# A change to a kernel

A Trainium2 kernel in Tile. Each change is traced through the code before it is run; then its result is given, and at the end why.

## The inputs

From the reference program:

~~~python
kernel_name = 'mk_adj_preln_d2_adj_512_86c548'
def setup_inputs(seed: int = 0):
    np.random.seed(seed)
    _w = jnp.asarray
    def _rec_inputs():
        import jax
        import jax.numpy as jnp
        _gk = jax.random.key(seed)
        x = -0.0003929 + 0.9999 * jax.random.normal(jax.random.fold_in(_gk, 1), (32, 512, 512), jnp.float32)
        _w = (1.0 + jnp.arange(512, dtype=jnp.float32)) ** -0.5
        _w = _w / _w.mean()
        _pij = jnp.clip(0.0078125 * _w[:, None] * _w[None, :], 0.0, 1.0)
        _a = jax.random.uniform(jax.random.fold_in(_gk, 2), (512, 512)) < _pij
        _a = jnp.logical_or(_a, jnp.eye(512, dtype=bool))
        _af = _a.astype(jnp.float32)
        _af = _af * jax.random.uniform(jax.random.fold_in(_gk, 3), (512, 512), jnp.float32, 0.05, 1)
        adj = _af
        return x, adj
    x, adj = _rec_inputs()
    def _L0_gnn_setup():
        import jax, jax.numpy as jnp
        import numpy as np
        B, N, D, O = (8, 4096, 512, 512)
        key = jax.random.key(seed)
        k1, k2, k3, k4 = jax.random.split(key, 4)
        x = jax.random.normal(k1, (B, N, D), dtype=jnp.float32)
        adj = jax.random.uniform(k2, (N, N), dtype=jnp.float32)
        weight = jax.random.normal(k3, (D, O), dtype=jnp.float32) * 0.02
        bias = jax.random.normal(k4, (O,), dtype=jnp.float32) * 0.02
        return {'x': x, 'adj': adj, 'weight': weight, 'bias': bias}
    _L0_gnn_all = _L0_gnn_setup()
    _L0_gnn_in = {k: v for k, v in _L0_gnn_all.items() if k in ('weight', 'bias', )}
    del _L0_gnn_all
    def _L1_gnn_setup():
        import jax, jax.numpy as jnp
        import numpy as np
        B, N, D, H = (4, 2048, 512, 8)
        HD = D // H
        key = jax.random.key(seed)
        ks = jax.random.split(key, 10)
        x = jax.random.normal(ks[0], (B, N, D), dtype=jnp.float32)
        adj = (jax.random.uniform(ks[1], (N, N)) < 0.1).astype(jnp.float32)
        s = 1.0 / np.sqrt(D)
        Wq = jax.random.normal(ks[2], (D, D), dtype=jnp.float32) * s
        Wk = jax.random.normal(ks[3], (D, D), dtype=jnp.float32) * s
        Wv = jax.random.normal(ks[4], (D, D), dtype=jnp.float32) * s
        Wo = jax.random.normal(ks[5], (D, D), dtype=jnp.float32) * s
        bq = jnp.zeros((D,), jnp.float32)
        bk = jnp.zeros((D,), jnp.float32)
        bv = jnp.zeros((D,), jnp.float32)
        bo = jnp.zeros((D,), jnp.float32)
        return {'x': x, 'adj': adj, 'Wq': Wq, 'bq': bq, 'Wk': Wk, 'bk': bk, 'Wv': Wv, 'bv': bv, 'Wo': Wo, 'bo': bo}
    _L1_gnn_all = _L1_gnn_setup()
    _L1_gnn_in = {k: v for k, v in _L1_gnn_all.items() if k in ('Wq', 'bq', 'Wk', 'bk', 'Wv', 'bv', 'Wo', 'bo', )}
    del _L1_gnn_all
    return {
        "x": x,
        "adj": adj,
        "L0_gnn_weight": _L0_gnn_in["weight"],
        "L0_gnn_bias": _L0_gnn_in["bias"],
        "L1_gnn_Wq": _L1_gnn_in["Wq"],
        "L1_gnn_bq": _L1_gnn_in["bq"],
        "L1_gnn_Wk": _L1_gnn_in["Wk"],
        "L1_gnn_bk": _L1_gnn_in["bk"],
        "L1_gnn_Wv": _L1_gnn_in["Wv"],
        "L1_gnn_bv": _L1_gnn_in["bv"],
        "L1_gnn_Wo": _L1_gnn_in["Wo"],
        "L1_gnn_bo": _L1_gnn_in["bo"],
    }
~~~

## The kernel

This version passes the check below.

~~~python
from contextlib import ExitStack
import concourse.bass as bass
import concourse.tile as tile
from concourse import mybir
from concourse.masks import make_identity
from concourse._compat import with_exitstack
F32 = mybir.dt.float32
I32 = mybir.dt.int32
U32 = mybir.dt.uint32
AF = mybir.ActivationFunctionType
ALU = mybir.AluOpType
AX = mybir.AxisListType
PSUM = bass.MemoryType.PSUM
DRAM = bass.MemoryType.DRAM
P = 128
HD = 64
EPS = 1e-5
NEG = 1e9
ROOM = 336, 384
@with_exitstack
def gnn_two_layers(ctx: ExitStack, tc: tile.TileContext, x, adj, w0, b0, wq, bq, wk, bk, wv, bv, wo, bo, out):
    nc = tc.nc
    B, N, D = x.shape
    C = N // P
    DC = D // P
    keep = ctx.enter_context(tc.tile_pool(name="keep", bufs=1))
    def big(name):
        return keep.tile([P, C, N], F32, name=name)
    xs, hs = [big(f"x{i}") for i in range(5)], [big(f"h0_{i}") for i in range(2)]
    adjT, yT, w0_s, sel, wvo = big("adjT"), big("yT"), big("w0_s"), big("sel"), big("wvo")
    adjT_s, w0_t, wvo_t = (keep.tile([P, 4, 2, N // 2], F32, name=n) for n in ("adjT_s", "w0_t", "wvo_t"))
    wv_s, wo_s = xs[3], xs[4]
    cvo = keep.tile([P, D], F32, name="cvo")
    cvo_c = keep.tile([P, DC], F32, name="cvo_c")
    b0_r = keep.tile([P, D], F32, name="b0_r")
    used = keep.tile([P, C], F32, name="used")
    before = keep.tile([P, C + 1], F32, name="before")
    idx = keep.tile([P, C, 8], U32, name="idx")
    flag = keep.tile([1, 1], I32, name="flag")
    ident = keep.tile([P, P], F32, name="ident")
    ones = keep.tile([P, P], F32, name="ones")
    mhalf = keep.tile([P, C], F32, name="mhalf")
    kept = dict(xs=xs, hs=hs, adjT=adjT, yT=yT, w0_s=w0_s, sel=sel, wv_s=wv_s, wo_s=wo_s, wvo=wvo, adjT_s=adjT_s, w0_t=w0_t,
                wvo_t=wvo_t, cvo=cvo, cvo_c=cvo_c, b0_r=b0_r, used=used, before=before, idx=idx, ident=ident, ones=ones, mhalf=mhalf)
    with ExitStack() as tmp, tc.manual_schedule():
        look = tmp.enter_context(tc.tile_pool(name="look", bufs=1))
        small = tmp.enter_context(tc.tile_pool(name="small0", bufs=4))
        ps_l = tmp.enter_context(tc.tile_pool(name="ps_l", bufs=1, space=PSUM))
        adj_s, mask = (look.tile([P, C, N], F32, name=n) for n in ("adj_s", "mask"))
        part = look.tile([P, D], F32, name="part")
        wt = [look.tile([P, DC, D], F32, name=f"wt{i}") for i in range(2)]
        bt = [look.tile([P, DC], F32, name=f"bt{i}") for i in range(2)]
        bv_c = look.tile([P, DC], F32, name="bv_c")
        wvT = yT
        def rows(w, c, n):
            return w.rearrange("(c p) o -> p c o", p=P)[:, c:c + n, :]
        for i, (t, w, c) in enumerate([(wv_s, wv, 0)] + [(wo_s, wo, c) for c in range(DC)] +
                                      [(wv_s, wv, c) for c in range(1, DC)]):
            (nc.sync, nc.scalar)[i % 2].dma_start(t[:, c:c + 1, :], rows(w, c, 1))
        for t, w in ((adj_s, adj), (xs[0], x[0])):
            for c in (0, 2):
                nc.sync.dma_start(t[:, c:c + 2, :], rows(w, c, 2))
        for t, w in [(wt[0], wq), (wt[1], wk), (w0_s, w0)] + [(xs[1], x[1])] * (B > 1):
            nc.sync.dma_start(t, rows(w, 0, C))
        make_identity(nc, ident)
        nc.gpsimd.memset(ones, 1.0)
        nc.gpsimd.memset(mhalf, -0.5)
        for t, v in ((bv_c, bv), (bt[0], bq), (bt[1], bk)):
            nc.gpsimd.dma_start(t, v.rearrange("(c p) -> p c", p=P))
        first = look.tile([P, 1], F32, name="first")
        nc.scalar.activation(first, ones[:, 0:1], AF.Relu)
        def transposed(t, dst):
            pts = [ps_l.tile([P, C, P], F32, name=f"pt{m}") for m in range(C)]
            for c in range(C):
                for m in range(C):
                    nc.tensor.transpose(pts[m][:, c, :], t[:, c, m * P:(m + 1) * P], ident)
                if c % 2 == 1:
                    yield
            for m in range(C):
                nc.scalar.copy(dst[:, m, :], pts[m].rearrange("p c q -> p (c q)"))
            yield
        def turn(i):
            pt = ps_l.tile([P, C, P], F32, name=f"pt{i}")
            for j in range(DC):
                nc.tensor.transpose(pt[:, j, :], wv_s[:, i, j * P:(j + 1) * P], ident)
            (nc.scalar.copy, nc.scalar.copy, nc.vector.tensor_copy, nc.vector.tensor_copy)[i](
                wvT[:, :, i * P:(i + 1) * P], pt)
        def scale(c):
            nc.scalar.activation(mask[:, c, :], adj_s[:, c, :], AF.Copy, bias=-1.0)
            nc.scalar.activation(mask[:, c, :], mask[:, c, :], AF.Copy, scale=NEG)
        norms = [Norm(nc, small, mhalf, xs[0], hs[0], [0, 1]), Norm(nc, small, mhalf, xs[0], hs[0], [2, 3])]
        top = look.tile([P, C, 8], F32, name="top")
        def peaks(c):
            nc.vector.max(top[:, c, :], mask[:, c, :])
            nc.vector.tensor_scalar(sel[:, c, :], mask[:, c, :], top[:, c, 0:1], None, op0=ALU.is_equal)
        def bias_part(j):
            if j == 0:
                nc.vector.tensor_scalar_mul(part, wo_s[:, 0, :], bv_c[:, 0:1])
            else:
                nc.vector.scalar_tensor_tensor(part, wo_s[:, j, :], bv_c[:, j:j + 1], part, op0=ALU.mult, op1=ALU.add)
        flips = transposed(adj_s, adjT)
        idle = ps_l.tile([P, C, P], F32, name="pt3")
        for i in range(14):
            nc.tensor.transpose(idle[:, i % C, :], ident, ident)
        turn(0)
        later = {(0, 2): 1, (1, 0): 2, (1, 2): 3}
        for i in range(DC):
            ps = ps_l.tile([P, D], F32, name="mm", bufs=2)
            for j in range(DC):
                if (i, j) in later:
                    turn(later[i, j])
                nc.tensor.matmul(ps, wvT[:, j, i * P:(i + 1) * P], wo_s[:, j, :], start=(j == 0), stop=(j == DC - 1))
            if i == 0:
                for j in range(DC):
                    bias_part(j)
            if i == 1:
                next(flips)
                peaks(0)
                peaks(1)
            if i == 2:
                next(flips)
                for n in (0, 1):
                    norms[0].stats(n)
                norms[0].power()
                for v, r in ((b0, b0_r), (bo, cvo)):
                    nc.gpsimd.dma_start(r, bass.AP(tensor=v.tensor, offset=v.offset, ap=[[0, P], [1, D]]))
                norms[1].stats(0)
                norms[0].offset()
                norms[1].stats(1)
                norms[1].power()
            nc.scalar.copy(wvo[:, i, :].rearrange("p (c q e) -> p q c e", q=4, c=4),
                           ps.rearrange("p (q c e) -> p q c e", q=4, c=4))
            if i < 2:
                scale(2 * i)
                scale(2 * i + 1)
            if i == 2:
                next(flips)
                norms[0].relu(0)
                norms[0].relu(1)
                peaks(2)
                norms[1].offset()
                peaks(3)
                norms[1].relu(0)
                norms[1].relu(1)
        both = look.tile([P, N], F32, name="both")
        nc.vector.tensor_add(both, sel[:, 0, :], sel[:, 1, :])
        for c in range(2, C):
            nc.vector.tensor_add(both, both, sel[:, c, :])
        gap = look.tile([P, C], F32, name="gap")
        nc.vector.tensor_sub(gap, top[:, :, 0], top[:, :, 1])
        least = look.tile([P, 1], F32, name="least")
        nc.vector.tensor_reduce(least, gap, AX.X, ALU.min)
        for i in range(4):
            sum_b(nc, adjT_s, adjT, i)
        sums = look.tile([P, 4], F32, name="sums")
        few = ps_l.tile([P, 4, C], F32, name="few")
        many = ps_l.tile([P, 4, C], F32, name="many")
        count, need, sure = (look.tile([P, 1], F32, name=n) for n in ("count", "need", "sure"))
        def squares(i):
            nc.scalar.activation(bt[i], bt[i], AF.Square, accum_out=sums[:, 2 * i + 1:2 * i + 2])
            nc.scalar.activation(wt[i], wt[i], AF.Square, accum_out=sums[:, 2 * i:2 * i + 1])
        def decide():
            nc.vector.tensor_reduce(count, many[:, 0, :], AX.X, ALU.add)
            fits = look.tile([P, 1], F32, name="fits")
            nc.vector.tensor_scalar(fits, count, float(ROOM[0]), None, op0=ALU.is_le)
            nc.vector.tensor_scalar(count, count, float(ROOM[1]), fits, op0=ALU.is_le, op1=ALU.add)
            nc.vector.tensor_reduce(need, many[:, 1, :], AX.X, ALU.add)
            nc.vector.tensor_scalar(need, need, 130.0, 1000.0, op0=ALU.mult, op1=ALU.add)
            nc.vector.tensor_tensor(sure, least, need, ALU.is_gt)
            nc.vector.tensor_mul(sure, sure, count)
        for d in range(DC):
            ps = ps_l.tile([P, N], F32, name="mm", bufs=2)
            for m in range(C):
                if d == 2 and m == 1:
                    nc.tensor.matmul(many[:, 0, :], ones, used, start=True, stop=True)
                    nc.tensor.matmul(many[:, 1, :], ones, sums, start=True, stop=True)
                if d == 3 and m == 2:
                    nc.tensor.matmul(few[0:1, 1, 0:1], sure, ones[:, 0:1], start=True, stop=True)
                if d == 3 and m == 0:
                    bias = ps_l.tile([P, D], F32, name="pt0")
                    nc.tensor.matmul(bias, ones, part, start=True, stop=True)
                nc.tensor.matmul(ps, hs[0][:, m, d * P:(d + 1) * P], adjT[:, m, :], start=(m == 0), stop=(m == C - 1))
            if d == 0:
                squares(0)
            nc.scalar.copy(yT[:, d, 0:N // 2 if d == 3 else N], ps[:, 0:N // 2 if d == 3 else N])
            if d == 0:
                squares(1)
                for m in range(C):
                    nc.tensor.matmul(few[:, 0, m:m + 1], both[:, m * P:(m + 1) * P], ones[:, 0:1],
                                     start=True, stop=True)
                if B > 1:
                    norms.append(Norm(nc, small, mhalf, xs[1], hs[1], range(C)))
                    norms[2].stats(0)
                nc.vector.tensor_scalar_min(used, few[:, 0, :], 1.0)
                if B > 1:
                    for c in range(1, C):
                        norms[2].stats(c)
                    norms[2].power()
                for i in range(2):
                    sum_b(nc, w0_t, w0_s, i)
                if B > 1:
                    norms[2].offset()
            if d == 2:
                decide()
                nc.vector.memset(before[:, 0:1], 0.0)
                for m in range(1, C + 1):
                    nc.vector.tensor_add(before[:, m:m + 1], before[:, m - 1:m], many[:, 0, m - 1:m])
                for c in (0, 1):
                    nc.vector.max_index(idx[:, c, :], top[:, c, :], mask[:, c, :])
                for i in range(3):
                    sum_a(nc, wvo_t, wvo, i)
        nc.vector.tensor_copy(flag, few[0:1, 1, 0:1])
        for c in (2, 3):
            nc.vector.max_index(idx[:, c, :], top[:, c, :], mask[:, c, :])
        nc.vector.tensor_copy(yT[:, 3, N // 2:N], ps[:, N // 2:N])
        nc.vector.tensor_add(cvo, bias, cvo)
        nc.vector.tensor_mul(part.rearrange("p (c q e) -> p c q e", q=4, c=4),
                             cvo.rearrange("p (q c e) -> p c q e", q=4, c=4),
                             ident.rearrange("p (q e) -> p q e", q=4).unsqueeze(1).broadcast_to([P, 4, 4, 32]))
        nc.vector.tensor_reduce(cvo_c, part.rearrange("p (c n) -> p c n", c=DC), AX.X, ALU.add)
        if B > 1:
            for c in range(C):
                norms[2].relu(c)
        for c in range(C):
            nc.vector.tensor_add(xs[0][:, c, :], xs[0][:, c, :], b0_r)
    single = nc.values_load(flag[0:1, 0:1])
    with tc.If(single > 2 * P - 1) as cmp:
        single_path(tc, x, wv, bv, wo, bo, out, kept, ROOM[0])
    with cmp.Else():
        with tc.If(single > P - 1) as cmp2:
            single_path(tc, x, wv, bv, wo, bo, out, kept, ROOM[1])
        with cmp2.Else():
            general_path(tc, x, adj, wq, bq, wk, bk, wv, bv, wo, bo, out, kept)
def blk(t, chunks, cols, half=256):
    return t[:, 2 * chunks:2 * chunks + 2, cols * half:(cols + 1) * half]
def sum_a(nc, s, t, i):
    a11, a12, a21, a22 = blk(t, 0, 0), blk(t, 1, 0), blk(t, 0, 1), blk(t, 1, 1)
    if i == 0:
        nc.vector.tensor_add(s[:, 0], a21, a22)
    elif i == 1:
        nc.vector.tensor_sub(s[:, 1], s[:, 0], a11)
    elif i == 2:
        nc.vector.tensor_sub(s[:, 2], a11, a21)
    else:
        nc.vector.tensor_sub(s[:, 3], a12, s[:, 1])
def sum_b(nc, s, t, i, half=256):
    b11, b12, b21, b22 = blk(t, 0, 0, half), blk(t, 0, 1, half), blk(t, 1, 0, half), blk(t, 1, 1, half)
    if i == 0:
        nc.vector.tensor_sub(s[:, 0], b12, b11)
    elif i == 1:
        nc.vector.tensor_sub(s[:, 1], b22, s[:, 0])
    elif i == 2:
        nc.vector.tensor_sub(s[:, 2], b22, b12)
    else:
        nc.vector.tensor_sub(s[:, 3], b21, s[:, 1])
class Norm:
    def __init__(self, nc, small, mhalf, src, dst, chunks):
        self.nc, self.small, self.mhalf = nc, small, mhalf
        self.src, self.dst, self.chunks = src, dst, chunks
        n = len(chunks)
        self.mv = small.tile([P, n, nc.vector.BN_AGGR_DIM], F32, name="mv")
        self.rstd = small.tile([P, n], F32, name="rstd")
        self.off = small.tile([P, n], F32, name="off")
    def stats(self, i):
        st = self.small.tile([P, self.nc.vector.BN_STATS_DIM], F32, name="st")
        self.nc.vector.bn_stats(st, self.src[:, self.chunks[i], :])
        self.nc.vector.bn_aggr(self.mv[:, i, :], st)
    def power(self):
        n = len(self.chunks)
        ve = self.small.tile([P, n], F32, name="ve")
        self.nc.vector.tensor_scalar_add(ve, self.mv[:, :, 1], EPS)
        self.nc.gpsimd.tensor_tensor(self.rstd, ve, self.mhalf[:, 0:n], ALU.pow)
    def offset(self):
        self.nc.vector.scalar_tensor_tensor(self.off, self.mv[:, :, 0], -1.0, self.rstd, op0=ALU.mult, op1=ALU.mult)
    def relu(self, i, blocks=False):
        c = self.chunks[i]
        dst, src = self.dst[:, c, :], self.src[:, c, :]
        if blocks:
            dst = dst.rearrange("p (q c e) -> p c q e", q=4, c=4)
            src = src.rearrange("p (c q e) -> p c q e", q=4, c=4)
        self.nc.scalar.activation(dst, src, AF.Relu,
                                  bias=self.off[:, i:i + 1], scale=self.rstd[:, i:i + 1])
@with_exitstack
def single_path(ctx: ExitStack, tc: tile.TileContext, x, wv, bv, wo, bo, out, kept, room):
    nc = tc.nc
    B, N, D = x.shape
    C, DC = N // P, D // P
    HALF, WIDE = N // 2, room // 2
    S = (room + 31) // 32
    (xs, hs, adjT, yT, w0_s, sel, wvo, adjT_s, w0_t, wvo_t, cvo, cvo_c, b0_r, used, before, idx, ident, ones,
     mhalf) = (kept[k] for k in ("xs", "hs", "adjT", "yT", "w0_s", "sel", "wvo", "adjT_s", "w0_t", "wvo_t", "cvo",
                                 "cvo_c", "b0_r", "used", "before", "idx", "ident", "ones", "mhalf"))
    consts = ctx.enter_context(tc.tile_pool(name="consts", bufs=1))
    work = ctx.enter_context(tc.tile_pool(name="work", bufs=1))
    small = ctx.enter_context(tc.tile_pool(name="small", bufs=4))
    ps_m = ctx.enter_context(tc.tile_pool(name="ps_m", bufs=6, space=PSUM))
    ps_t = ctx.enter_context(tc.tile_pool(name="ps_t", bufs=2, space=PSUM))
    dram = ctx.enter_context(tc.tile_pool(name="dram", bufs=3, space=DRAM))
    X, H0 = {0: xs[0], 1: xs[1]}, {0: hs[0], 1: hs[1]}
    PUT, H0S, H1, HS, HC, HT, HTS, Z, ZT, ZR = {}, {}, {}, {}, {}, {}, {}, {}, {}, {}
    def load_x(b):
        X[b] = xs[b % 5]
        for c in range(C):
            nc.sync.dma_start(X[b][:, c, :], x[b, c * P:(c + 1) * P, :])
    def product(a, sa, bt, sb, take, half=HALF):
        def gemm(bank, lhs, rhs, first):
            for m in range(2):
                for k in range(2):
                    nc.tensor.matmul(bank[:, m, 0:half], lhs[:, k, m * P:(m + 1) * P], rhs[:, k, :],
                                     start=(first and m == 0 and k == 0), stop=(k == 1), skip_group_check=True)
        u, v, w = None, None, None
        for piece in ("p1", "p5", "u2", "c11", "c22", "c12", "c21"):
            if piece == "p1":
                u = bank = ps_m.tile([P, 2, HALF], F32, name="mm")
                gemm(u, blk(a, 0, 0), blk(bt, 0, 0, half), True)
            elif piece == "p5":
                v = bank = ps_m.tile([P, 2, HALF], F32, name="mm")
                gemm(v, sa[:, 0], sb[:, 0], True)
            elif piece == "u2":
                bank = u
                gemm(u, sa[:, 1], sb[:, 1], False)
            elif piece == "c11":
                w = bank = ps_m.tile([P, 2, HALF], F32, name="mm")
                gemm(w, blk(a, 1, 0), blk(bt, 1, 0, half), True)
            elif piece == "c22":
                bank = u
                gemm(u, sa[:, 2], sb[:, 2], False)
            elif piece == "c12":
                bank = v
                gemm(v, sa[:, 3], blk(bt, 1, 1, half), False)
            else:
                bank = u
                gemm(u, blk(a, 1, 1), sb[:, 3], False)
            meanwhile = yield
            for f in meanwhile or ():
                f()
            take(piece, bank[:, :, 0:half])
    PLACE = {"p1": (0, 0), "p5": (1, 1), "u2": (0, 1), "c11": (0, 0), "c22": (1, 1), "c12": (0, 1), "c21": (1, 0)}
    def take_new(t):
        def take(piece, bank):
            dst = blk(t, *PLACE[piece])
            if piece in ("c11", "c22", "c12"):
                nc.vector.tensor_add(dst, bank, dst)
            else:
                nc.scalar.copy(dst, bank)
        return take
    def take_z(t):
        def take(piece, bank):
            i, k = PLACE[piece]
            dst = blk(t, i, k, WIDE)
            if piece in ("c11", "c22", "c12"):
                nc.vector.tensor_add(dst, bank, dst)
            else:
                for m in range(2):
                    nc.scalar.activation(dst[:, m, :], bank[:, m, :], AF.Identity,
                                         bias=cvo_c[:, 2 * i + m:2 * i + m + 1])
        return take
    def take_onto(t):
        def take(piece, bank):
            dst = blk(t, *PLACE[piece])
            nc.vector.tensor_add(dst, bank, dst)
        return take
    dest = consts.tile([P, C], I32, name="dest")
    place = consts.tile([P, C], I32, name="place")
    pos = consts.tile([P, C], F32, name="pos")
    yTs = sel.rearrange("p c (a n) -> p c a n", a=2)
    num = ctx.enter_context(tc.tile_pool(name="num", bufs=1))
    upper = num.tile([P, P], F32, name="upper")
    other = num.tile([P, C], F32, name="other")
    gap = num.tile([P, 1], F32, name="gap")
    def number_rows():
        counts = ps_t.tile([P, DC, P], F32, name="pt")
        nc.tensor.matmul(counts[:, 1, 0:C], upper, used, start=True, stop=True)
        nc.tensor.matmul(counts[:, 2, 0:1], upper, ones[:, 0:1], start=True, stop=True)
        nc.vector.tensor_add(pos, counts[:, 1, 0:C], before[:, 0:C])
        for m in range(C):
            nc.vector.tensor_scalar(other[:, m:m + 1], counts[:, 2, 0:1], float(m * P), before[:, C:C + 1],
                                    op0=ALU.add, op1=ALU.add)
        nc.vector.tensor_sub(other, other, pos)
        nc.vector.tensor_sub(pos, pos, other)
        nc.vector.tensor_mul(pos, pos, used)
        nc.vector.tensor_add(pos, pos, other)
        nc.vector.tensor_copy(dest, pos)
    def places():
        table = dram.tile([N, 1], I32, name="table", bufs=1)
        nc.sync.dma_start(table.rearrange("(c p) o -> p (c o)", p=P), dest)
        return table
    def look_up(table):
        for c in range(C):
            nc.gpsimd.indirect_dma_start(
                out=place[:, c:c + 1], out_offset=None, in_=table,
                in_offset=bass.IndirectOffsetOnAxis(ap=idx[:, c, 0:1], axis=0))
    def norm(src, dst, chunks):
        return Norm(nc, small, mhalf, src, dst, chunks)
    def ln0(b):
        H0[b] = hs[b % 2]
        return norm(X[b], H0[b], range(C))
    def add_b0(b, c):
        nc.vector.tensor_add(X[b][:, c, :], X[b][:, c, :], b0_r)
    def h0_sum(b, i):
        if i == 0:
            H0S[b] = work.tile([P, 4, 2, HALF], F32, name="h0s")
        sum_a(nc, H0S[b], H0[b], i)
    def yT_sum(b, i):
        sum_a(nc, yTs, yT, i)
    def aggregate(b):
        return product(H0[b], H0S[b], adjT, adjT_s, take_new(yT))
    def layer0(b):
        return product(yT, yTs, w0_s, w0_t, take_onto(X[b]))
    def layer0_rows(b):
        for c in range(C):
            bank = ps_m.tile([P, D], F32, name="mm")
            for d in range(DC):
                nc.tensor.matmul(bank, yT[:, d, c * P:(c + 1) * P], w0_s[:, d, :], start=(d == 0), stop=(d == DC - 1))
            for f in (yield) or ():
                f()
            nc.vector.tensor_add(X[b][:, c, :], bank, X[b][:, c, :])
    def put_h(b, c):
        if c == 0:
            HS[b] = dram.tile([N, D], F32, name="hs")
        if b == B - 1:
            nc.sync.dma_start(HS[b].rearrange("(c p) d -> p c d", p=P)[:, c:c + 2, :], H1[b][:, c:c + 2, :])
            return
        for i in range(c, c + 2):
            stored = nc.gpsimd.indirect_dma_start(
                out=HS[b], out_offset=bass.IndirectOffsetOnAxis(ap=dest[:, i:i + 1], axis=0),
                in_=H1[b][:, i, :], in_offset=None)
            nc.gpsimd.memset(gap, 0.0)
            for other_rows in PUT.setdefault(b, []):
                tc.declare_no_dep(stored.ins, other_rows.ins, reason="other rows")
            PUT[b].append(stored)
    def get_h(b):
        HC[b] = work.tile([P, S, P], F32, name="hc")
        rows = HS[b].rearrange("(s j) (q f) -> q j s f", j=32, q=4)
        for q in range(4):
            load = nc.sync.dma_start(HC[b][32 * q:32 * q + 32, :, :], rows[q][:, 0:S, :])
            for stored in PUT[b]:
                tc.add_manual_dep(load.ins, stored.ins.name, mybir.DependencyInfo(
                    mybir.DependencyClass.Sync, mybir.DependencyReason.DATA), reason="all rows")
    def get_all(b):
        for c in range(C):
            nc.gpsimd.indirect_dma_start(
                out=hs[0][:, c, :], out_offset=None, in_=HS[b],
                in_offset=bass.IndirectOffsetOnAxis(ap=idx[:, c, 0:1], axis=0))
    def transpose_all(r):
        pt = ps_t.tile([P, DC, P], F32, name="pt")
        for d in range(DC):
            nc.tensor.transpose(pt[:, d, :], hs[0][:, r, d * P:(d + 1) * P], ident)
        nc.scalar.copy(hs[1][:, :, r * P:(r + 1) * P], pt)
    def add_cvo(b, c):
        nc.vector.tensor_add(X[b][:, c, :], X[b][:, c, :], cvo)
    def layer1_rows(b):
        for r in range(C):
            bank = ps_m.tile([P, D], F32, name="mm")
            for d in range(DC):
                if d == 2 and r + 1 < C:
                    transpose_all(r + 1)
                nc.tensor.matmul(bank, hs[1][:, d, r * P:(r + 1) * P], wvo[:, d, :], start=(d == 0), stop=(d == DC - 1))
            x_r = X[b][:, r, :].rearrange("p (q c e) -> p q c e", q=4, c=4)
            nc.vector.tensor_add(x_r, bank.rearrange("p (c q e) -> p q c e", q=4, c=4), x_r)
            nc.sync.dma_start(out[b, r * P:(r + 1) * P, :], X[b][:, r, :])
            for i in range(2):
                add_z(B - 3 + r // 2, 2 * (r % 2) + i, nc.sync if r < 2 else nc.scalar)
    def transpose_h(b, r):
        if r == 0:
            HT[b] = adjT[:, :, 0:32 * S] if b == B - 2 else work.tile([P, DC, 32 * S], F32, name="hT")
        s0, s1 = 4 * r, min(4 * r + 4, S)
        nc.vector.transpose(HT[b][:, :, 32 * s0:32 * s1].rearrange("p c (s j) -> p s c j", j=32),
                            HC[b][:, s0:s1, :].rearrange("p s (c e) -> p s c e", c=4))
    def hT_sum(b, i):
        if i == 0:
            HTS[b] = adjT_s[:, :, :, 0:WIDE] if b == B - 2 else work.tile([P, 4, 2, WIDE], F32, name="hTs")
        sum_b(nc, HTS[b], HT[b], i, WIDE)
    def layer1(b):
        ZT[b] = work.tile([P, DC, 32 * S], F32, name="h0s" if b == B - 2 else "zs")
        if room < 32 * S:
            nc.gpsimd.memset(ZT[b][:, :, room:32 * S], 0.0)
        return product(wvo, wvo_t, HT[b], HTS[b], take_z(ZT[b]), WIDE)
    def put_z(b, s0, s1):
        if b not in Z:
            Z[b] = dram.tile([32 * S, D], F32, name="z")
            ZR[b] = work.tile([P, S, P], F32, name="hc" if b == B - 2 else "zr")
        nc.vector.transpose(ZR[b][:, s0:s1, :].rearrange("p s (c e) -> p s c e", c=4),
                            ZT[b][:, :, 32 * s0:32 * s1].rearrange("p c (s j) -> p s c j", j=32))
        rows = Z[b].rearrange("(s j) (q f) -> q j s f", j=32, q=4)
        for q in range(4):
            eng = nc.scalar if q > 1 and (b, s0) == (B - 2, 0) else nc.sync
            eng.dma_start(rows[q][:, s0:s1, :], ZR[b][32 * q:32 * q + 32, s0:s1, :])
    def finish(b):
        for c in range(C):
            nc.gpsimd.indirect_dma_start(
                out=X[b][:, c, :], out_offset=None, in_=Z[b],
                in_offset=bass.IndirectOffsetOnAxis(ap=place[:, c:c + 1], axis=0), compute_op=ALU.add)
    late_z = {B - 3: sel, B - 2: yT}
    def fetch(b):
        for c in range(C):
            nc.gpsimd.indirect_dma_start(
                out=late_z[b][:, c, :], out_offset=None, in_=Z[b],
                in_offset=bass.IndirectOffsetOnAxis(ap=place[:, c:c + 1], axis=0))
    def add_z(b, c, eng):
        nc.vector.tensor_add(X[b][:, c, :], late_z[b][:, c, :], X[b][:, c, :])
        eng.dma_start(out[b, c * P:(c + 1) * P, :], X[b][:, c, :])
    def store(b):
        for c in range(C):
            nc.sync.dma_start(out[b, c * P:(c + 1) * P, :], X[b][:, c, :])
    def run(steps, work_by_step):
        if steps is None:
            for todo in work_by_step:
                for f in todo:
                    f()
            return
        next(steps)
        for todo in work_by_step:
            try:
                steps.send(todo)
            except StopIteration:
                return
    with tc.manual_schedule():
        nc.gpsimd.affine_select(out=upper, in_=ones, compare_op=ALU.is_ge, fill=0.0, base=-1,
                                pattern=[[1, P]], channel_multiplier=-1)
        for b in range(B + 1):
            todo = [[] for _ in range(21)]
            def put(batch, step, f, *args):
                if 0 <= batch < B:
                    todo[step].append(lambda: f(batch, *args))
            put(b - 2, 15 if b == B - 1 else 1, fetch if b > B - 2 else finish)
            if b < 2:
                put(b + 2, 2 * b, load_x)
            if b > 0:
                put(b + 3, 15, load_x)
            for i, step in enumerate((0, 1, 2, 3) if b != 1 else (1, 2, 3, 4)):
                put(b + 1, step, h0_sum, i)
            put(b - 2, 14 if b == B - 1 else 0, put_z, 0, 6)
            if b == B - 1:
                put(b - 2, 13, put_z, 6, S)
            for r, step in enumerate((10, 11, 12) if b in (1, B - 1) else (5, 7, 8) if b < B else ()):
                put(b - 1, step, transpose_h, r)
            for c, step in enumerate((1, 3, 9, 12) if b == 0 else (9, 10, 11, 12) if b == B - 2 else (14, 15, 17, 19)):
                put(b + 1, step, add_b0, c)
            if b < B:
                H1[b] = work.tile([P, C, D], F32, name="h1")
                halves = [norm(X[b], H1[b], [0, 1]), norm(X[b], H1[b], [2, 3])]
            put(b, 6 if b > 0 else 2, lambda b: halves[0].stats(0))
            put(b, 6 if b > 0 else 2, lambda b: halves[0].stats(1))
            put(b, 6 if b > 0 else 2, lambda b: halves[0].power())
            put(b, 7 if b > 0 else 3, lambda b: halves[1].stats(0))
            put(b, 7 if b > 0 else 3, lambda b: halves[0].offset())
            put(b, 10 if b == B - 1 else 8 if b > 0 else 7, lambda b: halves[0].relu(0, b < B - 1))
            put(b, 8 if b > 0 else 7, lambda b: halves[1].stats(1))
            put(b, 8 if b > 0 else 7, lambda b: halves[1].power())
            put(b, 10 if b == B - 1 else 9 if b > 0 else 7, lambda b: halves[0].relu(1, b < B - 1))
            put(b, 10 if b == B - 1 else 9, put_h, 0)
            put(b, 9 if b > 0 else 8, lambda b: halves[1].offset())
            put(b, 10 if b > 0 else 9, lambda b: halves[1].relu(0, b < B - 1))
            put(b, 10, lambda b: halves[1].relu(1, b < B - 1))
            put(b, 11, put_h, 2)
            if b < B - 1:
                put(b - 2, 12, store)
            if b < B - 1:
                put(b, 16, get_h)
            else:
                put(b, 13, get_all)
                for c in range(C):
                    put(b, 15 + c, add_cvo, c)
            for i, step in enumerate((12, 13, 13, 14) if b in (1, B - 1) else (11, 11, 12, 12) if b < B else ()):
                put(b - 1, step, hT_sum, i)
            for i, step in enumerate((13, 13, 13, 14) if b in (0, B - 2) else (14, 15, 16, 18)):
                put(b + 1, step, yT_sum, i)
            if b < B and b != B - 2:
                put(b - 1, 20, put_z, 6, S)
            ahead = []
            put(b + 2, 8, lambda b: ahead.append(ln0(b)))
            for c, step in enumerate((9, 10, 13, 13) if b > 0 else (8, 9, 10, 11)):
                put(b + 2, step, lambda b, c: ahead[0].stats(c), c)
            put(b + 2, 14 if b > 0 else 11, lambda b: ahead[0].power())
            put(b + 2, 17 if b > 0 else 12, lambda b: ahead[0].offset())
            for c, step in enumerate((17, 18, 19, 20) if b > 0 else (12, 13, 14, 14)):
                put(b + 2, step, lambda b, c: ahead[0].relu(c), c)
            if b == 0:
                put(0, 1, lambda b: number_rows())
                for i in (2, 3):
                    put(0, 12, lambda b, i: sum_b(nc, w0_t, w0_s, i), i)
                todo[3] += todo[4] + todo[5] + todo[6]
                run(layer0_rows(0), todo[0:4])
            if b == B - 1:
                put(b, 18, lambda b: transpose_all(0))
            if b == 1:
                tables = []
                put(1, 0, lambda b: tables.append(places()))
                put(1, 16, lambda b: look_up(tables[0]))
                put(1, 5, lambda b: sum_a(nc, wvo_t, wvo, 3))
            if 0 < b < B:
                run(layer0(b), todo[0:7])
            elif b == B:
                run(None, todo[0:7])
            run(aggregate(b + 1) if b + 1 < B else layer1(b - 2) if b < B else None, todo[7:14])
            run(layer1(b - 1) if 0 < b < B and b != B - 2 else None, todo[14:21])
        layer1_rows(B - 1)
@with_exitstack
def general_path(ctx: ExitStack, tc: tile.TileContext, x, adj, wq, bq, wk, bk, wv, bv, wo, bo, out, kept):
    nc = tc.nc
    B, N, D = x.shape
    H = D // HD
    C = N // P
    DC = D // P
    assert N == 512 and D == 512 and DC == H // 2
    xs, hs, adjT, yT, w0_s, mask, wv_s, wo_s, h1s, b0_r, ident = (
        kept[k] for k in ("xs", "hs", "adjT", "yT", "w0_s", "sel", "wv_s", "wo_s", "wvo", "b0_r", "ident"))
    consts = ctx.enter_context(tc.tile_pool(name="consts", bufs=1))
    work = ctx.enter_context(tc.tile_pool(name="work", bufs=2))
    small = ctx.enter_context(tc.tile_pool(name="small", bufs=5))
    ps_s = ctx.enter_context(tc.tile_pool(name="ps_s", bufs=4, space=PSUM))
    ps_t = ctx.enter_context(tc.tile_pool(name="ps_t", bufs=2, space=PSUM))
    ps_m = ctx.enter_context(tc.tile_pool(name="ps_m", bufs=2, space=PSUM))
    X = {}
    def load_x(b):
        X[b] = xs[b % 3]
        for c in range(C):
            nc.sync.dma_start(X[b][:, c, :], x[b, c * P:(c + 1) * P, :])
    def load_w(w, name):
        t = kept[name].rearrange("p a b n -> p a (b n)")
        nc.sync.dma_start(t, w.rearrange("(c p) o -> p c o", p=P))
        return t
    def load_row(v, t):
        nc.gpsimd.dma_start(t, bass.AP(tensor=v.tensor, offset=v.offset, ap=[[0, P], [1, D]]))
        return t
    def load_col(v, name):
        t = consts.tile([P, DC], F32, name=name)
        nc.gpsimd.dma_start(t, v.rearrange("(c p) -> p c", p=P))
        return t
    load_x(0)
    nc.scalar.dma_start(mask, adj.rearrange("(c p) m -> p c m", p=P))
    wq_s, bq_c = load_w(wq, "adjT_s"), load_col(bq, "bq_c")
    wk_s, bk_c = load_w(wk, "w0_t"), load_col(bk, "bk_c")
    bv_r, bo_r = load_row(bv, kept["cvo"]), load_row(bo, consts.tile([P, D], F32, name="bo_r"))
    mhalf = consts.tile([P, 1], F32, name="mhalf")
    nc.gpsimd.memset(mhalf, -0.5)
    for c in range(C):
        nc.vector.tensor_scalar(mask[:, c, :], mask[:, c, :], 1.0, NEG, op0=ALU.subtract, op1=ALU.mult)
    def norm_relu(src, dst):
        st = small.tile([P, nc.vector.BN_STATS_DIM], F32, name="st")
        nc.vector.bn_stats(st, src)
        mv = small.tile([P, nc.vector.BN_AGGR_DIM], F32, name="mv")
        nc.vector.bn_aggr(mv, st)
        ve = small.tile([P, 1], F32, name="ve")
        nc.vector.tensor_scalar_add(ve, mv[:, 1:2], EPS)
        rstd = small.tile([P, 1], F32, name="rstd")
        nc.gpsimd.tensor_tensor(rstd, ve, mhalf, ALU.pow)
        nc.vector.tensor_scalar(dst, src, mv[:, 0:1], 0.0, op0=ALU.subtract, op1=ALU.max)
        nc.scalar.activation(dst, dst, AF.Copy, scale=rstd)
    H0, YT, H1, H1T, Q, K, V, OT = {}, {}, {}, {}, {}, {}, {}, {}
    def ln0(b, c):
        if c == 0:
            H0[b] = hs[0]
        norm_relu(X[b][:, c, :], H0[b][:, c, :])
        nc.gpsimd.tensor_add(X[b][:, c, :], X[b][:, c, :], b0_r)
    def aggregate(b, d):
        if d == 0:
            YT[b] = hs[1]
        ps = ps_m.tile([P, N], F32, name="mm")
        for m in range(C):
            nc.tensor.matmul(ps, H0[b][:, m, d * P:(d + 1) * P], adjT[:, m, :], start=(m == 0), stop=(m == C - 1))
        nc.scalar.copy(YT[b][:, d, :], ps)
    def layer0(b, c):
        ps = ps_m.tile([P, D], F32, name="mm")
        for d in range(DC):
            nc.tensor.matmul(ps, YT[b][:, d, c * P:(c + 1) * P], w0_s[:, d, :], start=(d == 0), stop=(d == DC - 1))
        nc.vector.tensor_add(X[b][:, c, :], ps, X[b][:, c, :])
        H1[b, c] = h1s[:, c, :]
        norm_relu(X[b][:, c, :], H1[b, c])
        nc.gpsimd.tensor_add(X[b][:, c, :], X[b][:, c, :], bo_r)
    def transpose_h(b, c):
        if c == 0:
            H1T[b] = hs[1]
        pt = ps_t.tile([P, DC, P], F32, name="pt")
        for d in range(DC):
            nc.tensor.transpose(pt[:, d, :], H1[b, c][:, d * P:(d + 1) * P], ident)
        nc.vector.tensor_copy(H1T[b][:, :, c * P:(c + 1) * P], pt)
    def query(b, o):
        if o == 0:
            Q[b] = work.tile([P, DC, N], F32, name="q")
        ps = ps_m.tile([P, N], F32, name="mm")
        for d in range(DC):
            nc.tensor.matmul(ps, wq_s[:, d, o * P:(o + 1) * P], H1T[b][:, d, :], start=(d == 0), stop=(d == DC - 1))
        nc.vector.tensor_scalar(Q[b][:, o, :], ps, bq_c[:, o:o + 1], HD ** -0.5, op0=ALU.add, op1=ALU.mult)
    def key(b, o):
        if o == 0:
            K[b] = work.tile([P, DC, N], F32, name="k")
        ps = ps_m.tile([P, N], F32, name="mm")
        for d in range(DC):
            nc.tensor.matmul(ps, wk_s[:, d, o * P:(o + 1) * P], H1T[b][:, d, :], start=(d == 0), stop=(d == DC - 1))
        nc.scalar.activation(K[b][:, o, :], ps, AF.Identity, bias=bk_c[:, o:o + 1])
    def value(b, c):
        if c == 0:
            V[b] = work.tile([P, C, D], F32, name="v")
        ps = ps_m.tile([P, D], F32, name="mm")
        for d in range(DC):
            nc.tensor.matmul(ps, H1T[b][:, d, c * P:(c + 1) * P], wv_s[:, d, :], start=(d == 0), stop=(d == DC - 1))
        nc.vector.tensor_add(V[b][:, c, :], ps, bv_r)
    E, PT = {}, {}
    STEPS = C * H // 4
    TILES = [(0, 0), (0, 1), (1, 0), (1, 1)]
    def where(g):
        b, r = divmod(g, STEPS)
        p, r = divmod(r, C // 2)
        return b, p, 2 * r
    def scores(g):
        b, p, c0 = where(g)
        tiles = []
        for dc, s in TILES:
            c, rows = c0 + dc, slice(s * HD, (s + 1) * HD)
            ps = ps_s.tile([P, N], F32, name="s")
            nc.tensor.matmul(ps, Q[b][rows, p, c * P:(c + 1) * P], K[b][rows, p, :], start=True, stop=True)
            tiles.append(ps)
        for (dc, s), ps in zip(TILES, tiles):
            e = work.tile([P, N], F32, name="e", bufs=7)
            nc.vector.tensor_add(e, ps, mask[:, c0 + dc, :])
            nmax = small.tile([P, 1], F32, name="nmax")
            nc.vector.tensor_reduce(nmax, e, AX.X, ALU.max, negate=True)
            rs = small.tile([P, 1], F32, name="rs")
            nc.scalar.activation(e, e, AF.Exp, bias=nmax, accum_out=rs)
            ri = small.tile([P, 1], F32, name="ri")
            nc.vector.reciprocal(ri, rs)
            nc.vector.tensor_scalar_mul(e, e, ri)
            E[g, dc, s] = e
    def transpose_p(g, dc, s):
        b, p, c0 = where(g)
        c = c0 + dc
        if c == 0:
            PT[b, p, s] = work.tile([P, C, N], F32, name="pT", bufs=2)
        e = E.pop((g, dc, s))
        pt = ps_t.tile([P, C, P], F32, name="pt")
        for k in range(C):
            nc.tensor.transpose(pt[:, k, :], e[:, k * P:(k + 1) * P], ident)
        nc.scalar.copy(PT[b, p, s][:, :, c * P:(c + 1) * P], pt)
    def attend(b, p):
        if p == 0:
            OT[b] = yT
        ps = ps_m.tile([P, N], F32, name="mm")
        for k in range(C):
            for s in range(2):
                h = 2 * p + s
                nc.tensor.matmul(ps[s * HD:(s + 1) * HD, :], V[b][:, k, h * HD:(h + 1) * HD], PT[b, p, s][:, k, :],
                                 start=(k == 0), stop=(k == C - 1))
        nc.scalar.copy(OT[b][:, p, :], ps)
    def project(b, c):
        ps = ps_m.tile([P, D], F32, name="mm")
        for d in range(DC):
            nc.tensor.matmul(ps, OT[b][:, d, c * P:(c + 1) * P], wo_s[:, d, :], start=(d == 0), stop=(d == DC - 1))
        nc.vector.tensor_add(X[b][:, c, :], ps, X[b][:, c, :])
        nc.sync.dma_start(out[b, c * P:(c + 1) * P, :], X[b][:, c, :])
    plan = {}
    def at(first, piece, ahead, n=4):
        for i in range(n):
            plan.setdefault(divmod(first + i, 4), []).append((piece, ahead, i))
    at(0, aggregate, 1)
    at(4, project, -1)
    at(8, lambda b, i: load_x(b), 2, n=1)
    at(8, layer0, 1)
    at(14, transpose_h, 1)
    at(18, query, 1)
    at(22, key, 1)
    at(26, value, 1)
    at(20, ln0, 2)
    for c in range(C):
        ln0(0, c)
    if B > 1:
        load_x(1)
    for piece in (aggregate, layer0, transpose_h, query, key, value):
        for i in range(4):
            piece(0, i)
    if B > 1:
        for c in range(C):
            ln0(1, c)
    for g in range(B * STEPS + STEPS):
        b, r = divmod(g, STEPS)
        if b < B:
            scores(g)
        for slot, tile_ in enumerate(TILES):
            done = g - 1
            if 0 <= done < B * STEPS:
                transpose_p(done, *tile_)
            for piece, ahead, i in plan.get((r, slot), ()):
                if (b < B and 0 <= b + ahead < B) or (b == B and ahead == -1):
                    piece(b + ahead, i)
        done = g - 1
        if 0 <= done < B * STEPS and done % (C // 2) == C // 2 - 1:
            attend(*where(done)[:2])
_INS = ["x", "adj", "L0_gnn_weight", "L0_gnn_bias", "L1_gnn_Wq", "L1_gnn_bq", "L1_gnn_Wk", "L1_gnn_bk",
        "L1_gnn_Wv", "L1_gnn_bv", "L1_gnn_Wo", "L1_gnn_bo"]
_OUTS = [((32, 512, 512), "float32")]
def kernel(**inputs):
    import numpy as _np
    import concourse.bacc as _bacc
    import concourse.tile as _tile
    from concourse import mybir as _mybir
    from concourse.bass_utils import run_bass_kernel_spmd as _run
    nc = _bacc.Bacc("TRN2", target_bir_lowering=False, num_devices=1)
    arrays, args = {}, []
    for name in _INS:
        a = _np.ascontiguousarray(inputs[name])
        arrays[f"in_{name}_dram"] = a
        args.append(nc.dram_tensor(f"in_{name}_dram", a.shape, _mybir.dt.from_np(a.dtype), kind="ExternalInput").ap())
    for i, (shape, dtype) in enumerate(_OUTS):
        dt = _mybir.dt.from_np(_np.dtype(dtype))
        args.append(nc.dram_tensor(f"out_{i}_dram", shape, dt, kind="ExternalOutput").ap())
    with _tile.TileContext(nc) as tc:
        gnn_two_layers(tc, *args)
    r = _run(nc, [arrays], core_ids=[0])
    got = tuple(r.results[0][f"out_{i}_dram"] for i in range(len(_OUTS)))
    return got[0]
~~~

## The check

Each version is built for the chip and then run in the instruction-level simulator with its race detector on. The run must end, and the outputs must be finite and agree with the reference within bounds. A version can fail by a data race, a semaphore race, a deadlock, NaN or inf, wrong values, a read of memory that it has not written, or a refusal by the build. The simulator fills memory that was never written with NaN and refuses most reads of bytes that still belong to an earlier tile. Tile gives a tile its slot at its first write; tiles of one tag take their slots in the order in which the code first writes them, while other ready work may be reordered; a deadlock over slots is found when the kernel is built.

## Change 1, to the kernel above

~~~diff
--- before.py
+++ after.py
@@ -65,8 +65,6 @@
         make_identity(nc, ident)
         nc.gpsimd.memset(ones, 1.0)
         nc.gpsimd.memset(mhalf, -0.5)
-        for t, v in ((bv_c, bv), (bt[0], bq), (bt[1], bk)):
-            nc.gpsimd.dma_start(t, v.rearrange("(c p) -> p c", p=P))
         first = look.tile([P, 1], F32, name="first")
         nc.scalar.activation(first, ones[:, 0:1], AF.Relu)
         def transposed(t, dst):
@@ -100,9 +98,11 @@
                 nc.vector.scalar_tensor_tensor(part, wo_s[:, j, :], bv_c[:, j:j + 1], part, op0=ALU.mult, op1=ALU.add)
         flips = transposed(adj_s, adjT)
         idle = ps_l.tile([P, C, P], F32, name="pt3")
-        for i in range(14):
+        for i in range(20):
             nc.tensor.transpose(idle[:, i % C, :], ident, ident)
         turn(0)
+        for i in range(4):
+            nc.tensor.transpose(idle[:, i % C, :], ident, ident)
         later = {(0, 2): 1, (1, 0): 2, (1, 2): 3}
         for i in range(DC):
             ps = ps_l.tile([P, D], F32, name="mm", bufs=2)
@@ -110,9 +110,6 @@
                 if (i, j) in later:
                     turn(later[i, j])
                 nc.tensor.matmul(ps, wvT[:, j, i * P:(i + 1) * P], wo_s[:, j, :], start=(j == 0), stop=(j == DC - 1))
-            if i == 0:
-                for j in range(DC):
-                    bias_part(j)
             if i == 1:
                 next(flips)
                 peaks(0)
@@ -124,6 +121,8 @@
                 norms[0].power()
                 for v, r in ((b0, b0_r), (bo, cvo)):
                     nc.gpsimd.dma_start(r, bass.AP(tensor=v.tensor, offset=v.offset, ap=[[0, P], [1, D]]))
+            for t, v in ((bv_c, bv), (bt[0], bq), (bt[1], bk)):
+                nc.gpsimd.dma_start(t, v.rearrange("(c p) -> p c", p=P))
                 norms[1].stats(0)
                 norms[0].offset()
                 norms[1].stats(1)
@@ -152,6 +151,8 @@
         nc.vector.tensor_reduce(least, gap, AX.X, ALU.min)
         for i in range(4):
             sum_b(nc, adjT_s, adjT, i)
+        for j in range(DC):
+            bias_part(j)
         sums = look.tile([P, 4], F32, name="sums")
         few = ps_l.tile([P, 4, C], F32, name="few")
         many = ps_l.tile([P, 4, C], F32, name="many")
@@ -182,7 +183,7 @@
                 nc.tensor.matmul(ps, hs[0][:, m, d * P:(d + 1) * P], adjT[:, m, :], start=(m == 0), stop=(m == C - 1))
             if d == 0:
                 squares(0)
-            nc.scalar.copy(yT[:, d, 0:N // 2 if d == 3 else N], ps[:, 0:N // 2 if d == 3 else N])
+            nc.scalar.copy(yT[:, d, :], ps)
             if d == 0:
                 squares(1)
                 for m in range(C):
@@ -210,10 +211,9 @@
                 for i in range(3):
                     sum_a(nc, wvo_t, wvo, i)
         nc.vector.tensor_copy(flag, few[0:1, 1, 0:1])
+        nc.vector.tensor_add(cvo, bias, cvo)
         for c in (2, 3):
             nc.vector.max_index(idx[:, c, :], top[:, c, :], mask[:, c, :])
-        nc.vector.tensor_copy(yT[:, 3, N // 2:N], ps[:, N // 2:N])
-        nc.vector.tensor_add(cvo, bias, cvo)
         nc.vector.tensor_mul(part.rearrange("p (c q e) -> p c q e", q=4, c=4),
                              cvo.rearrange("p (q c e) -> p c q e", q=4, c=4),
                              ident.rearrange("p (q e) -> p q e", q=4).unsqueeze(1).broadcast_to([P, 4, 4, 32]))
@@ -484,7 +484,7 @@
                             ZT[b][:, :, 32 * s0:32 * s1].rearrange("p c (s j) -> p s c j", j=32))
         rows = Z[b].rearrange("(s j) (q f) -> q j s f", j=32, q=4)
         for q in range(4):
-            eng = nc.scalar if q > 1 and (b, s0) == (B - 2, 0) else nc.sync
+            eng = nc.scalar if q > 1 and b == B - 2 else nc.sync
             eng.dma_start(rows[q][:, s0:s1, :], ZR[b][32 * q:32 * q + 32, s0:s1, :])
     def finish(b):
         for c in range(C):
@@ -583,7 +583,7 @@
                 todo[3] += todo[4] + todo[5] + todo[6]
                 run(layer0_rows(0), todo[0:4])
             if b == B - 1:
-                put(b, 18, lambda b: transpose_all(0))
+                put(b, 19, lambda b: transpose_all(0))
             if b == 1:
                 tables = []
                 put(1, 0, lambda b: tables.append(places()))
~~~

### Trace

**Step 1. Hunks in order.**
1. The loads of `bv_c`, `bt[0]`, `bt[1]` are removed from before `first`.
2. Idle transposes go from 14 to 20, and four more follow `turn(0)`. They touch PSUM tag `pt3`.
3. `bias_part` is removed from i == 0 of the weight product.
4. The three loads reappear in the `for i in range(DC)` loop. The header sits at twelve spaces and the load at sixteen, just ahead of the four `norms[...]` lines. They touch `bv_c`, `bt`, `small0` and the GpSimd queue.
5. `bias_part` comes after the `sum_b(nc, adjT_s, ...)` loop.
6. `yT[:, d, :]` is copied whole by ScalarE for every d.
7. `cvo` is added before `max_index`, and the half copy on VectorE goes.
8. `put_z` uses `nc.scalar` for q > 1 at both parts of batch B-2.
9. `transpose_all(0)` moves from step 18 to 19.

**Step 2. Idle transposes.** `idle` is the first `pt3` tile. Its last write is now after `turn(0)`, which allocates `pt0`. `turn(3)` at (1, 2) makes the next `pt3` tile, and by then every `idle` access is behind it in code order. The column index is `i % C`, from 0 to 3, so the bank of four 128-column blocks is never overrun. Source and identity are both `ident`, written by `make_identity`. The TensorE additions form no cycle.

**Step 3. What does the new `for t, v` loop contain?** After the change the text reads:

- at twelve spaces, `for t, v in ((bv_c, bv), (bt[0], bq), (bt[1], bk)):`
- at sixteen, `nc.gpsimd.dma_start(t, v.rearrange(...))`
- at sixteen, `norms[1].stats(0)`, `norms[0].offset()`, `norms[1].stats(1)`, `norms[1].power()`

`if i == 2:` is also at twelve spaces. The new header therefore closes that block after the `b0_r`/`cvo` loads. The four norm lines, formerly in the `if` body, now belong to the `for` body. Python accepts the indentation. The body runs three times for each i, twelve times in all, starting at i = 0.

**Step 4. First trip, i = 0, t = bv_c.** The four matmuls of i = 0 are issued, with `turn(1)` among them. `if i == 1` and `if i == 2` are false. The for loop then runs:

- `norms[1].stats(0)` reads `xs[0][:, 2, :]`, loaded by `nc.sync.dma_start`, and writes `norms[1].mv[:, 0, :]`. That input is written.
- `norms[0].offset()` issues `scalar_tensor_tensor(self.off, self.mv[:, :, 0], -1.0, self.rstd, ...)`.

Who has written `norms[0].mv`? Only `stats` does, through `bn_aggr(self.mv[:, i, :], st)`, and its only calls for `norms[0]` are in `for n in (0, 1): norms[0].stats(n)` under `if i == 2`. Who has written `norms[0].rstd`? Only `power` does, called as `norms[0].power()` under the same condition. `Norm.__init__` calls `small.tile` three times and writes nothing. So at i = 0 both inputs are read with no writer before them in the trace.

**Step 5. Could scheduling put the writes first?** Dependencies follow code order: the later `stats` and `power` at i = 2 are writes after this read, so they must stay behind it. No order is available in which this first offset sees written bytes. The tiles have not even had the first write that would give them a slot. Where the read lands is not shown, but either way it is of memory nobody wrote for this tile.

**Step 6. Does the value matter later?** At i = 2 `norms[0].stats` and `power` precede the loop, so the offset is recomputed from good data before `norms[0].relu(0)`. A final value could thus be right, yet the bad reads at i = 0 and i = 1 have already been made, six of them. The check fails on such a read itself.

**Step 7. The other repeated lines.** `norms[1].power()` at i = 0 follows both its stats, so `mv` is complete and `mhalf` was memset. At i = 3 it rewrites the same numbers in `rstd` after `norms[1].relu`. That is write after read, which Tile orders. The three small loads are repeated four times with the same bytes, the last at i = 3. `st` and `ve` tiles cycle through four buffers, each consumed at once, so no slot wait is circular.

**Step 8. `bias_part` moved.** It reads `bv_c`, loaded above, and `wo_s`. `xs[4]` is not reloaded before `single_path`. `part` is finished in code order before `matmul(bias, ones, part, ...)` at d == 3, m == 0. `squares` reads `bt` after the last load. Nothing stale here.

**Step 9. `yT` and `cvo`.** At d = 3 the ScalarE copy covers columns 0 to 511, so the half formerly done by VectorE is included. `ps` alternates over two `mm` buffers. `cvo` adds `bias`, produced at d == 3, before the multiply into `part` that consumes it. `max_index` touches neither tile.

**Step 10. `put_z` queue.** For b = B-2, rows q = 2 and 3 of the second part move to the ScalarE queue. Each q names a different column block of `Z[b]`. `fetch` reads `Z` as a tracked tile, and Tile gives it waits on the writers; the Trainium skill says two DMAs are unordered without a completion wait, and tracked dependencies supply that here.

**Step 11. `transpose_all(0)` at step 19.** For b = 31, `run(layer1(30), todo[14:21])` sends seven lists, and step 19 is the sixth. `get_all` is at step 13, so `hs[0]` is filled earlier in the code. `layer1_rows(B - 1)` comes after the loop and reads `hs[1]` for r = 0 then. It closes.

**Step 12. Weighing.** One fault stands, and it is on every schedule: the re-indented body makes `norms[0].offset()` run at i = 0, two trips before `mv` and `rstd` of `norms[0]` get any write. It is also met early, in the setup phase. The forecast is a read of never-written memory. A NaN report from the same read, or a build complaint about a tile without a slot, is the less likely form.

Verdict before the run: it reads memory that it has not written, or goes out of bounds (chance of passing: 3 in 100).

### Result

The version read memory that it had not written, or went out of bounds.

~~~text
RuntimeError: Attempt to read data for sbuf tensor mv_126 (id: 40) accessed memory that's uninitialized
~~~

## Trying a fix

Steps 3 and 4 found this fault. The message's `mv_126` is an sbuf tile named `mv`, likely that of `norms[0]`, read by `norms[0].offset()` at i = 0 before its `stats`. The loads must sit inside `if i == 2:`, which returns the four norm lines there.

~~~diff
--- before.py
+++ after.py
@@ -122,6 +122,6 @@
                 for v, r in ((b0, b0_r), (bo, cvo)):
                     nc.gpsimd.dma_start(r, bass.AP(tensor=v.tensor, offset=v.offset, ap=[[0, P], [1, D]]))
-            for t, v in ((bv_c, bv), (bt[0], bq), (bt[1], bk)):
-                nc.gpsimd.dma_start(t, v.rearrange("(c p) -> p c", p=P))
+                for t, v in ((bv_c, bv), (bt[0], bq), (bt[1], bk)):
+                    nc.gpsimd.dma_start(t, v.rearrange("(c p) -> p c", p=P))
                 norms[1].stats(0)
                 norms[0].offset()
~~~

The three loads run once at i = 2, and the four norm lines again follow both `norms[0].stats` calls and `norms[0].power()`. `bias_part` and `squares` still come later in the code, so `bv_c` and `bt` are written first. No tile or PSUM bank is added. The remaining risk is a fault in the moved `put_z` queue or the added idle transposes that the early stop hid; both looked ordered, so a pass is likely. Chance of passing: 93 in 100.

The patched version passed the check.

The pass bears out that `norms[0].offset()` has its writers once the four norm lines are back inside `if i == 2:`, behind `norms[0].stats(n)` and `norms[0].power()`, and no second fault showed in the simulator; the patched version was not run on a chip. The patch cures the fault, adds no order beyond the code's, and gives up no part of the change. The word "must" in the try is too strong: the loads only have to leave the four norm lines inside the `if` body, so placing them after `norms[1].power()` in the same block would also do. The other hunks passed together; none was tested alone.

## Why change 1 failed

A statement belongs to the innermost block open at its indentation, and a header at the level of `if i == 2:` closes that block. That is Python's rule, and the printed code decides the case by it. In the kernel before the change the four norm lines sat in the `if` body, behind `norms[0].stats(n)` and `norms[0].power()`.

On a chip (not run) the code suggests no harm: `off` is recomputed at i = 2 from written `mv` and `rstd` before `norms[0].relu(0)`, and the repeated loads and statistics rewrite equal values.

The trace in hindsight. The forecast was right, by the right cause. Step 3 found the block boundary and step 4 decided it; both hold. The counts hold too: 3 × 4 = 12 trips of the body, and 3 × 2 = 6 offset calls before i = 2. Step 5 left open where the read lands; the run showed a build that went through and a refused read in the simulator. Step 10 leaned on Tile tracking `Z` rather than on a printed wait. The patched version keeps the moved `bias_part`, the whole `yT` copy, the `put_z` queue and `transpose_all(0)` at step 19, so its pass settles those doubts for the simulator only.

To carry over. When a change puts a statement or a block header into an indented Python block, compare its indentation with the lines around it, and list which old lines each block has lost or gained. Then, on the first trip, check that each tile read in the new body already has a writer.
